# Causal masking of the self-attention scores moved from TensorE to a VectorE add-and-min pass, with negated queries and the matching changes in the query split and the exponential

A Trainium2 kernel in raw Bass, reviewed for correctness before it was run.

## The reference

~~~python
import numpy as np
import jax
import jax.numpy as jnp
def _softmax(x, axis=-1):
    return jax.nn.softmax(x, axis=axis)
def _gelu(x):
    return jax.nn.gelu(x, approximate=True)
def _silu(x):
    return jax.nn.silu(x)
def _sigmoid(x):
    return jax.nn.sigmoid(x)
def _layernorm(x, axis=-1, eps=1e-05):
    m = jnp.mean(x, axis=axis, keepdims=True)
    v = jnp.var(x, axis=axis, keepdims=True)
    return (x - m) / jnp.sqrt(v + eps)
def _scatter_add(tgt, idx, src, axis=0):
    return tgt.at[idx].add(src)
def _segment_sum(src, seg, n):
    return jax.ops.segment_sum(src, seg, n)
kernel_name = 'mk_decoder_preln_d1_seqx_r4_344046'
def setup_inputs(seed: int=0):
    np.random.seed(seed)
    _w = jnp.asarray
    def _rec_inputs():
        import jax
        import jax.numpy as jnp
        _rk = jax.random.key(seed)
        x = -0.000125 + 0.9999 * jax.random.normal(jax.random.fold_in(_rk, 1), (8, 512, 256), jnp.float32)
        _lenS = 512 - jax.random.randint(jax.random.fold_in(_rk, 7), (8,), 0, max(1, 512 // 4) + 1, jnp.int32)
        _lenS2 = 512 - jax.random.randint(jax.random.fold_in(_rk, 8), (8,), 0, max(1, 512 // 4) + 1, jnp.int32)
        _ctx_1024P = jax.random.normal(jax.random.fold_in(_rk, 11), (8, 16, 256), jnp.float32)
        _ctx_1024c = jax.random.dirichlet(jax.random.fold_in(_rk, 511), 0.3 * jnp.ones((16,), jnp.float32), (8, 512))
        _ctx_1024t = jnp.einsum('bsk,bkd->bsd', _ctx_1024c, _ctx_1024P)
        _ctx_1024t = _ctx_1024t * jax.lax.rsqrt(jnp.mean(jnp.square(_ctx_1024t)) + 1e-12) * 0.953939
        ctx_1024 = -1.52775e-05 + 0.999936 * (_ctx_1024t + 0.3 * jax.random.normal(jax.random.fold_in(_rk, 611), (8, 512, 256), jnp.float32))
        return (x, ctx_1024)
    x, ctx_1024 = _rec_inputs()
    def _L0_attn_setup():
        import jax, jax.numpy as jnp
        import numpy as np
        NUM_HEADS = 16
        key = jax.random.key(seed)
        ks = jax.random.split(key, 5)
        B, N, C = (2, 512, 256)
        x = jax.random.normal(ks[0], (B, N, C), dtype=jnp.float32)
        s_in = 1.0 / np.sqrt(C)
        Wq = jax.random.normal(ks[1], (C, 2 * C), dtype=jnp.float32) * s_in
        Wk = jax.random.normal(ks[2], (C, 2 * C), dtype=jnp.float32) * s_in
        Wv = jax.random.normal(ks[3], (C, 2 * C), dtype=jnp.float32) * s_in
        Wo = jax.random.normal(ks[4], (2 * C, C), dtype=jnp.float32) * (1.0 / np.sqrt(2 * C))
        return {'x': x, 'Wq': Wq, 'Wk': Wk, 'Wv': Wv, 'Wo': Wo}
    _L0_attn_all = _L0_attn_setup()
    _L0_attn_in = {k: v for k, v in _L0_attn_all.items() if k in ('Wq', 'Wk', 'Wv', 'Wo')}
    del _L0_attn_all
    def _L0_xattn_setup():
        import jax, jax.numpy as jnp
        import numpy as np
        import math
        NHEADS = 16
        CAUSAL = True
        NEG_INF = -1e+18
        key = jax.random.key(seed)
        kq, kk, kv = jax.random.split(key, 3)
        B, S, D = (4, 2048, 256)
        q = jax.random.normal(kq, (B, S, D), dtype=jnp.float32)
        k = jax.random.normal(kk, (B, S, D), dtype=jnp.float32)
        v = jax.random.normal(kv, (B, S, D), dtype=jnp.float32)
        return {'q': q, 'k': k, 'v': v}
    _L0_xattn_all = _L0_xattn_setup()
    _L0_xattn_in = {k: v for k, v in _L0_xattn_all.items() if k in ()}
    del _L0_xattn_all
    def _L0_ffn_setup():
        import jax, jax.numpy as jnp
        import numpy as np
        INT4_QMAX = 7.0
        def simulate_quantize_int4(w):
            scale = jnp.max(jnp.abs(w)) / INT4_QMAX
            q = jnp.clip(jnp.round(w / scale), -8.0, 7.0)
            return q * scale
        key = jax.random.key(seed)
        k_x, k_w, k_bias, k_a, k_b = jax.random.split(key, 5)
        d_in, features, rank = (256, 256, 16)
        x = jax.random.normal(k_x, (4, 2048, d_in), dtype=jnp.float32)
        kernel = jax.random.normal(k_w, (d_in, features), dtype=jnp.float32)
        bias = jax.random.normal(k_bias, (features,), dtype=jnp.float32)
        a = jax.random.normal(k_a, (d_in, rank), dtype=jnp.float32) * (1.0 / np.sqrt(d_in))
        b = jax.random.normal(k_b, (rank, features), dtype=jnp.float32) * 0.01
        return {'x': x, 'kernel': kernel, 'bias': bias, 'a': a, 'b': b}
    _L0_ffn_all = _L0_ffn_setup()
    _L0_ffn_in = {k: v for k, v in _L0_ffn_all.items() if k in ('kernel', 'bias', 'a', 'b')}
    del _L0_ffn_all
    return {'x': x, 'ctx_1024': ctx_1024, 'L0_attn_Wq': _L0_attn_in['Wq'], 'L0_attn_Wk': _L0_attn_in['Wk'], 'L0_attn_Wv': _L0_attn_in['Wv'], 'L0_attn_Wo': _L0_attn_in['Wo'], 'L0_ffn_kernel': _L0_ffn_in['kernel'], 'L0_ffn_bias': _L0_ffn_in['bias'], 'L0_ffn_a': _L0_ffn_in['a'], 'L0_ffn_b': _L0_ffn_in['b']}
def reference(x, ctx_1024, L0_attn_Wq, L0_attn_Wk, L0_attn_Wv, L0_attn_Wo, L0_ffn_kernel, L0_ffn_bias, L0_ffn_a, L0_ffn_b):
    import jax
    import jax.numpy as jnp
    def _L0_attn_ref(x, Wq, Wk, Wv, Wo):
        import jax, jax.numpy as jnp
        import numpy as np
        NUM_HEADS = 16
        B, N, C = x.shape
        H = NUM_HEADS
        hd = C // H
        def proj(W):
            return (x @ W).reshape(B, N, H, 2 * hd).transpose(0, 2, 1, 3)
        q = proj(Wq)
        k = proj(Wk)
        v = proj(Wv)
        q_r, q_i = (q[..., :hd], q[..., hd:])
        k_r, k_i = (k[..., :hd], k[..., hd:])
        v_r, v_i = (v[..., :hd], v[..., hd:])
        scores = (jnp.einsum('bhnd,bhmd->bhnm', q_r, k_r) + jnp.einsum('bhnd,bhmd->bhnm', q_i, k_i)) / jnp.sqrt(jnp.float32(hd))
        causal = jnp.tril(jnp.ones((N, N), dtype=bool))
        scores = jnp.where(causal[None, None], scores, -jnp.inf)
        probs = jax.nn.softmax(scores, axis=-1)
        out_r = jnp.einsum('bhnm,bhmd->bhnd', probs, v_r)
        out_i = jnp.einsum('bhnm,bhmd->bhnd', probs, v_i)
        out = jnp.concatenate([out_r, out_i], axis=-1)
        out = out.transpose(0, 2, 1, 3).reshape(B, N, 2 * C)
        return out @ Wo
    def _L0_xattn_ref(q, k, v):
        import jax, jax.numpy as jnp
        import numpy as np
        import math
        NHEADS = 16
        CAUSAL = True
        NEG_INF = -1e+18
        B, S, D = q.shape
        hd = D // NHEADS
        qh = q.reshape(B, S, NHEADS, hd)
        kh = k.reshape(B, S, NHEADS, hd)
        vh = v.reshape(B, S, NHEADS, hd)
        scores = jnp.einsum('bsqd,bskd->bsqk', qh, kh) / math.sqrt(hd)
        if CAUSAL:
            mask = jnp.tril(jnp.ones((NHEADS, NHEADS), dtype=bool))
            scores = jnp.where(mask, scores, jnp.asarray(NEG_INF, scores.dtype))
        attn = jax.nn.softmax(scores, axis=-1)
        out = jnp.einsum('bsqk,bskd->bsqd', attn, vh)
        return out.reshape(B, S, D)
    def _L0_ffn_ref(x, kernel, bias, a, b):
        import jax, jax.numpy as jnp
        import numpy as np
        INT4_QMAX = 7.0
        def simulate_quantize_int4(w):
            scale = jnp.max(jnp.abs(w)) / INT4_QMAX
            q = jnp.clip(jnp.round(w / scale), -8.0, 7.0)
            return q * scale
        w = simulate_quantize_int4(kernel)
        y = jnp.einsum('bsd,df->bsf', x, w) + bias
        lora = jnp.einsum('bsr,rf->bsf', jnp.einsum('bsd,dr->bsr', x, a), b)
        return y + lora
    x = x + _L0_attn_ref(_layernorm(x, axis=-1), L0_attn_Wq, L0_attn_Wk, L0_attn_Wv, L0_attn_Wo)
    x = x + _L0_xattn_ref(_layernorm(x, axis=-1), ctx_1024, ctx_1024)
    x = x + _L0_ffn_ref(_layernorm(x, axis=-1), L0_ffn_kernel, L0_ffn_bias, L0_ffn_a, L0_ffn_b)
    return x
_drawn_inputs = setup_inputs
def setup_inputs(seed=0):
    import zlib
    import numpy as np
    out = dict(_drawn_inputs(seed))
    spreads = {}
    factors = {'L0_ffn_a': 8.0, 'L0_ffn_b': 8.0}
    for name, (base, spread) in spreads.items():
        noise = np.random.default_rng([zlib.crc32(name.encode()), seed]).standard_normal(out[name].shape)
        drawn = base * np.exp(spread * noise) if base else spread * noise
        out[name] = jnp.asarray(drawn.astype(out[name].dtype))
    for name, factor in factors.items():
        out[name] = (out[name] * factor).astype(out[name].dtype)
    return out
~~~

## The kernel before

This version passed the check below.

Parts that the change does not touch are left out, as marked.

~~~python
from contextlib import ExitStack
import concourse.bass as bass
from concourse import mybir
F32 = mybir.dt.float32
F32R = mybir.dt.float32r
BF16 = mybir.dt.bfloat16
ALU = mybir.AluOpType
ACT = mybir.ActivationFunctionType
AX_X = mybir.AxisListType.X
P = 128
MASKED = -1.0e30
EPS = 1e-5
QMAX = 7.0
ROUND = 1.5 * 2.0 ** 23
class Count:
    def __init__(self):
        self.total = 0
    def up(self, n=1):
        self.total += n
        return self.total
    def now(self, back=0):
        return self.total - back
# ... lines 23 to 25 left out
def decoder_layer(nc, x, ctx_in, wq, wk, wv, wo, ffn_w, ffn_bias, ffn_a, ffn_b, out):
    N_BATCH, T, C = x.shape
    W = wq.shape[1]
    NH = 16
    D = W // NH
    HD = C // NH
    G = 4
    NG = NH // G
    NT = T // P
    CC = C // P
    RANK = ffn_a.shape[1]
    SLOTS = 2
    STACK = 3 * D
    SCALE = float(HD) ** -0.5
    assert D * G == P and D == 32 and NG == 4 and NT == 4 and CC == 2 and HD == 16 and T == 512
    UNITS = 10
    SHIFT = 1
    LN_PARTS = 2
    STACK_DMAS = 6
    RING = 4
    LAG, KEEP_LAG = 3, 4
    CHUNKS = NH // 4
    COFF = [4 * 4 * HD * (j * (j + 1) // 2) for j in range(CHUNKS + 1)]
# ... lines 49 to 53 left out
    with ExitStack() as ctx:
        def sb(name, shape, dt=F32):
            return ctx.enter_context(nc.sbuf_tensor(name, shape, dt))
        def psum(name, shape, dt=F32):
            return ctx.enter_context(nc.psum_tensor(name, shape, dt))
        def sem(name):
            return ctx.enter_context(nc.semaphore(name))
# ... lines 61 to 73 left out
        wo_sb = sb("wo_sb", [P, NG, C])
        neg_max = sb("neg_max", [P, 2, G, NT])
        row_sum = sb("row_sum", [P, 2, G, NT])
        row_inv = sb("row_inv", [P, G, NT])
# ... lines 78 to 93 left out
        head_scores = sb("head_scores", [P, NH, NH])
        head_probs = sb("head_probs", [P, NH, NH])
        head_max = sb("head_max", [P, NH])
        head_sum = sb("head_sum", [P, NH])
        head_inv = sb("head_inv", [P, NH])
        head_out = sb("head_out", [P, C])
        ln_raw = sb("ln_raw", [P, 3, NT, 6])
        touched = sb("touched", [P, 3, 1])
        ln_mv = sb("ln_mv", [P, 3, NT, 2])
        ln_var = sb("ln_var", [P, 3, NT])
        ln_rstd = sb("ln_rstd", [P, 3, NT])
        ln_negm = sb("ln_negm", [P, 3, NT])
        ln_bias = sb("ln_bias", [P, 3, NT])
        ident = sb("ident", [P, P])
        ident_b = sb("ident_b", [P, P], BF16)
        mask_q = sb("mask_q", [P, P], BF16)
        ones = sb("ones", [P, P])
        minus_half, minus_one, eps = sb("minus_half", [P, NT]), sb("minus_one", [P, NT]), sb("eps", [P, NT])
        head_mask = sb("head_mask", [P, NH, NH], BF16)
        bias_bc = sb("bias_bc", [P, C])
        scal = sb("scal", [P, 8])
        end_spare = sb("end_spare", [P, 3 * C])
        flat = prod[:, :, :].rearrange("p a n -> p (a n)")
        w_raw = flat[:, 0:CC * 3 * W].rearrange("p (c n) -> p c n", c=CC)
        fw_raw = flat[:, CC * 3 * W:CC * 3 * W + CC * C].rearrange("p (c n) -> p c n", c=CC)
        fw_q = flat[:, CC * 3 * W + CC * C:CC * 3 * W + 2 * CC * C].rearrange("p (c n) -> p c n", c=CC)
        a_raw = x2n[:, 0, 0:CC * RANK].rearrange("p (c r) -> p c r", c=CC)
        a_t = x2n[0:RANK, 1, 0:C]
        b_raw = x2n[0:RANK, 2, 0:C]
        bias_row = x2n[0:1, 3, 0:C]
        max_line = x2[0:1, 0, 0:P]
        score_bank = [psum(f"score_bank{n}", [P, T]) for n in range(3)]
        turn_bank = [psum(f"turn_bank{n}", [P, T]) for n in range(2)]
        misc = [psum(f"misc{n}", [P, T]) for n in range(2)]
        acc_bank = psum("acc_bank", [P, T])
        w_loaded, wo_loaded, small_loaded = sem("w_loaded"), sem("wo_loaded"), sem("small_loaded")
# ... lines 130 to 140 left out
        x2t_psum, x2t_hi_ready, x2t_ready = sem("x2t_psum"), sem("x2t_hi_ready"), sem("x2t_ready")
        qk_psum, qk_hi_ready, qk_lo_ready = sem("qk_psum"), sem("qk_hi_ready"), sem("qk_lo_ready")
        v_psum, v_ready = sem("v_psum"), sem("v_ready")
        stacked, scored, max_taken = sem("stacked"), sem("scored"), sem("max_taken")
        exp_done, turned, probs_kept, pv_done = sem("exp_done"), sem("turned"), sem("probs_kept"), sem("pv_done")
        acc_saved = sem("acc_saved")
# ... lines 147 to 154 left out
                                                  sem("hpv_sum"), sem("h_out"))
        last_x_loaded = sem("last_x_loaded")
        end_preset, end_turned = sem("end_preset"), sem("end_turned")
        end_qk_vector, end_qk_pool, end_qk_sum = sem("end_qk_vector"), sem("end_qk_pool"), sem("end_qk_sum")
        end_shifted, end_exp, end_normal = sem("end_shifted"), sem("end_exp"), sem("end_normal")
        end_pv_vector, end_pv_pool, end_pv_sum = sem("end_pv_vector"), sem("end_pv_pool"), sem("end_pv_sum")
        end_added, last_wo, last_x1 = sem("end_added"), sem("last_wo"), sem("last_x1")
        last_ln1_stats, last_ln1_scale, last_x1n = sem("last_ln1_stats"), sem("last_ln1_scale"), sem("last_x1n")
        end_ln2_stats, end_ln2_scale, end_x2n = sem("end_ln2_stats"), sem("end_ln2_scale"), sem("end_x2n")
        end_x2t_psum, end_x2t_hi, end_x2t_lo = sem("end_x2t_psum"), sem("end_x2t_hi"), sem("end_x2t_lo")
        end_y_psum, end_y, first_y_stored = sem("end_y_psum"), sem("end_y"), sem("first_y_stored")
        x2_ready, x1_kept, yb_ready = sem("x2_ready"), sem("x1_kept"), sem("yb_ready")
        block = ctx.enter_context(nc.Block())
        def query_units():
            for h in range(G):
                yield [(h, 3, 0, T)], (3 * P, 1, 0)
            for h in range(G):
                yield [(h, 2, 0, 3 * P), (h, 0, 3 * P, P)], (2 * P, 2, P)
            for h in range(0, G, 2):
                yield [(h, 1, 0, 2 * P), (h + 1, 1, 2 * P, 2 * P)], (P, 2, 2 * P)
        QUERY_UNITS = list(query_units())
        assert len(QUERY_UNITS) == UNITS
        def turned_place(n):
            if n < G:
                return probs_t[:, n, :, 3 * P:4 * P]
            if n < 2 * G:
                return probs_t[:, n - G, :, 2 * P:3 * P]
            h = 2 * (n - 2 * G)
            return probs_t[:, h:h + 2, 0:2, P:2 * P]
        VALUE_PARTS = [(0, 0, P, T, P), (0, 3, 2 * P, 3 * P, 0), (1, 1, P, T, P), (2, 2, 2 * P, T, 2 * P),
                       (3, 3, 3 * P, T, 3 * P)]
        def stages(i, g):
            def group(ahead):
                b, n = divmod(g + ahead, NG)
                return (b, n) if ok(i + b) else None
            return {"C": group(0), "A": group(1), "N": group(-1)}
        def values_pair(i, g):
            if g == 3 and ok(i + 1):
                return 0
            return 1 if g == 0 and ok(i) else None
        def tiles(i, g):
            def tile(back):
                b, t = divmod(g - back, NT)
                return (b - 1, t) if ok(i + b - 1) else None
            return tile(2), tile(3), tile(4)
        def score_products(engine, t, chunks):
            for j in chunks:
                keys = 4 * (j + 1)
                last = engine.tensor_tensor(
                    qk_prod[:, COFF[j]:COFF[j + 1]].rearrange("p (q k d) -> p q k d", q=4, d=HD),
                    x1n[:, t, 4 * j * HD:4 * (j + 1) * HD].rearrange("p (q o d) -> p q o d", o=1, d=HD)
                    .to_broadcast([P, 4, keys, HD]),
                    ctx_sb[:, t, 0:keys * HD].rearrange("p (o k d) -> p o k d", o=1, d=HD)
                    .to_broadcast([P, 4, keys, HD]), ALU.mult)
            return last
        LAST = N_BATCH - 1
        END_TILES = range(1, 2 * NT)
        END_HALVES = range(6)
        POOL_DIMS, VECTOR_DIMS = (12, HD), ((0, 6), (6, 12))
        POOL_KEYS, VECTOR_KEYS = (2, 3), (0, 1)
        KOFF = [16 * HD * 4 * j - 4 * 4 * HD * (j * (j - 1) // 2) for j in range(CHUNKS + 1)]
        PAIRS = COFF[-1] // HD
# ... lines 217 to 267 left out
        def _(sp):
# ... lines 269 to 282 left out
            def body(i):
                for g in range(NG):
# ... lines 285 to 292 left out
                    if st["A"]:
                        s = st["A"][1] % SLOTS
                        wait(sp, scored, n_free.up(UNITS) - UNITS * SLOTS)
                        def stack(to, n, part):
                            sp.dma_start(to[n * D:(n + 1) * D, s, :, :].bitcast(F32),
                                         part[:, :].bitcast(F32)).then_inc(stacked, 16)
                        sp.wait_ge(qk_hi_ready, n_hi.up())
                        stack(stack_q, 0, q_hi)
                        stack(stack_q, 2, q_hi)
                        sp.wait_ge(qk_lo_ready, n_lo.up())
                        stack(stack_q, 1, q_lo)
                        sp.wait_ge(qk_hi_ready, n_hi.up())
                        stack(stack_k, 0, k_hi)
                        stack(stack_k, 1, k_hi)
# ... lines 307 to 329 left out
        def _(pe):
# ... lines 331 to 337 left out
            n_unit, n_turned, n_group, n_attn = Count(), Count(), Count(), Count()
            def take(bank, reader, count):
                for s, total in readers[bank]:
                    wait(pe, s, total)
                count.up()
                readers[bank][:] = [(reader, count.total)]
                return misc[bank]
            def mm(*args, **kw):
                return nc.tensor.matmul(*args, **kw)
            def split_terms(a_hi, a_lo, b_hi, b_lo):
# ... lines 348 to 363 left out
            def ffn_scale():
                bank = take_for_setup(0, setup_dve, 3)
                pe.wait_ge(setup_dve, 2)
                mm(bank[:, 0:1], ones[0:1, 0:P], scal[0:1, 1:2], start=True, stop=True).then_inc(setup_pe, 1)
            def ffn_bias_rows():
                bank = take_for_setup(1, setup_act, 2)
                mm(bank[:, 0:C], ones[0:1, 0:P], bias_row, start=True, stop=True).then_inc(setup_pe, 1)
            def ffn_low_rank():
                bank = take_for_setup(1, wf_hi_ready, 1)
                pe.wait_ge(setup_act, 1)
                for c in range(CC):
                    last = mm(bank[:, c * C:(c + 1) * C], a_t[:, c * P:(c + 1) * P], b_raw, start=True, stop=True)
                last.then_inc(setup_pe, 1)
            def transpose_tokens(src, sem_out, c, which, reader, count):
                bank = take(which, reader, count)
                for t in range(NT):
                    last = nc.tensor.transpose(bank[:, t * P:(t + 1) * P], src[:, t, c * P:(c + 1) * P], ident[:, :])
                last.then_inc(sem_out, 1)
            def project_qk(g, which):
                bank = take(1 - which, qk_lo_ready, r_lo)
                n = 0
                for c in range(CC):
                    for wpart, xpart in split_terms(w_hi, w_lo, xt_hi, xt_lo):
                        last = mm(bank[:, :], wpart[:, c, which * W + g * P:which * W + (g + 1) * P],
                                  xpart[:, c, :], start=(n == 0), stop=(n == 5))
                        n += 1
                last.then_inc(qk_psum, 1)
            def project_v(pair, half):
                bank = take(1, v_ready, r_v)
                for t in range(2):
                    tok = (2 * half + t) * P
                    n = 0
                    for c in range(CC):
                        for wpart, xpart in split_terms(w_hi, w_lo, xt_hi, xt_lo):
                            last = mm(bank[:, t * 2 * P:(t + 1) * 2 * P], xpart[:, c, tok:tok + P],
                                      wpart[:, c, 2 * W + pair * 2 * P:2 * W + (pair + 1) * 2 * P],
                                      start=(n == 0), stop=(n == 5))
                            n += 1
                last.then_inc(v_psum, 1)
            def score_unit(n, slot):
                wait(pe, exp_done, n_unit.up() - 3)
                bank = score_bank[(n_unit.total - 1) % 3]
                parts, (col, count, step) = QUERY_UNITS[n]
                for k, (h, blk, at, width) in enumerate(parts):
                    mm(bank[:, at:at + width], stack_q[0:STACK, slot, h, blk * P:(blk + 1) * P],
                       stack_k[0:STACK, slot, h, 0:width], start=(k == 0), stop=False, skip_group_check=True)
                if count == 1:
                    o, m = bank[:, col:col + P], mask_q[:, :]
                else:
                    o = bank[:, :].rearrange("p (a n) -> p a n", n=P)[:, col // P:col // P + step // P + 1:step // P, :]
                    m = mask_q[:, None, :].to_broadcast([P, 2, P])
                mm(o, ident_b[:, :], m, start=False, stop=True, skip_group_check=True).then_inc(scored, 1)
            def turn_unit():
                pe.wait_ge(exp_done, n_turned.up())
                wait(pe, probs_kept, n_turned.total - 2)
                unit = n_turned.total - 1
                for j in range(NT):
                    last = nc.tensor.transpose(turn_bank[unit % 2][:, j * P:(j + 1) * P],
                                               probs[:, unit % RING, j * P:(j + 1) * P], ident[:, :])
                last.then_inc(turned, 1)
            def attend(group):
                pe.wait_ge(probs_kept, UNITS * n_group.up())
                wait(pe, acc_saved, n_group.total - 1)
                if group % 2 == 0:
                    pe.wait_ge(v_ready, n_v.up(2))
                for k, (blk, row, c0, c1, q0) in enumerate(VALUE_PARTS):
                    for h in range(G):
                        last = mm(acc_bank[h * D:(h + 1) * D, q0:q0 + c1 - c0], values[:, group, blk, h * D:(h + 1) * D],
                                  probs_t[:, h, row, c0:c1], start=(k == 0), stop=(k == len(VALUE_PARTS) - 1),
                                  skip_group_check=True)
                last.then_inc(pv_done, 1)
            def spread_inverses():
                pe.wait_ge(inv_spread, n_group.total)
                bank = take(0, attn_ready, r_attn)
                for t in range(NT):
                    last = mm(bank[:, t * P:(t + 1) * P], inv_wide[:, t, :], ident[:, :], start=True, stop=True)
                last.then_inc(inv_psum, 1)
            def output_projection(half):
                bank = take(1 - half, x1_added, r_x1)
                for t in range(2):
                    for k in range(NG):
                        last = mm(bank[:, t * C:(t + 1) * C],
                                  attn_t[:, k, (2 * half + t) * P:(2 * half + t + 1) * P],
                                  wo_sb[:, k, :], start=(k == 0), stop=(k == NG - 1))
# ... lines 448 to 624 left out
        def _(act):
# ... lines 626 to 634 left out
            def layernorm(which, src, dst, part):
                if part == 0:
                    act.wait_ge(ln_scale[which], n_ln[which].up())
                for t in (2 * part, 2 * part + 1):
                    last = nc.scalar.activation(dst[:, t, :], src[:, t, :], ACT.Identity,
                                                bias=ln_bias[:, which, t:t + 1], scale=ln_rstd[:, which, t:t + 1])
                last.then_inc(ln_done[which], 1)
            nc.scalar.preload_act_table_set("natural_log_exp_and_others")
# ... lines 643 to 648 left out
            def keep_values(pair, half):
# ... lines 650 to 652 left out
                copy(values[:, 2 * pair:2 * pair + 2, 2 * half:2 * half + 2, :],
                     misc[1][:, :].rearrange("p (t s n) -> p s t n", t=2, s=2)).then_inc(v_ready, 1)
            def other_weights():
                copy(w_hi[:, :, 2 * W:], w_raw[:, :, 2 * W:]).then_inc(w_hi_ready, 1)
                for which in (0, 1):
                    for c in range(CC):
                        last = copy(other_rows(by_row(w_hi, c), which), other_rows(by_head(w_raw, c), which))
                last.then_inc(w_hi_ready, 1)
            def exponential(n, group):
                act.wait_ge(max_taken, n_unit.up())
                unit = n_unit.total - 1
                wait(act, turned, n_unit.total - RING)
                if n == 0:
                    wait(act, inv_ready, unit // UNITS - 1)
                ring = group % 2
                for h, blk, at, width in QUERY_UNITS[n][0]:
                    last = nc.scalar.activation(probs[:, unit % RING, at:at + width],
                                                score_bank[unit % 3][:, at:at + width], ACT.Exp,
                                                bias=neg_max[:, ring, h, blk:blk + 1],
                                                accum_out=row_sum[:, ring, h, blk:blk + 1])
                last.then_inc(exp_done, 1)
            def keep_turned(n):
                act.wait_ge(turned, n_kept.up())
                unit = n_kept.total - 1
                if n == 0:
                    wait(act, pv_done, unit // UNITS)
                src = turn_bank[unit % 2][:, :]
                place = turned_place(n)
                if n < 2 * G:
                    src = src.rearrange("p (b q) -> p b q", q=P)
                else:
                    src = src.rearrange("p (h b q) -> p h b q", b=2, q=P)
                copy(place, src).then_inc(probs_kept, 1)
            def keep_acc():
# ... lines 687 to 689 left out
            def widen_inverses():
                act.wait_ge(inv_ready, n_wide.up())
                wait(act, inv_psum, n_wide.total - 1)
                copy(inv_wide[:, :, :].rearrange("p t (h d) -> p t h d", d=D),
                     row_inv[:, :, :].rearrange("p h t -> p t h")[:, :, :, None].to_broadcast([P, NT, G, D])
                     ).then_inc(inv_spread, 1)
            def body(i):
                for g in range(NG):
                    st = stages(i, g)
                    scored_tile, attended, added = tiles(i, g)
                    pair = values_pair(i, g)
                    for n in range(UNITS):
                        if st["A"] and n in (1, 2):
                            act.wait_ge(qk_psum, n_qk.up())
                            if n == 1:
                                wait(act, stacked, n_staged.up(16 * STACK_DMAS) - 16 * STACK_DMAS)
                                nc.scalar.activation(q_hi[:, :], misc[1][:, :], ACT.Identity,
                                                     scale=SCALE).then_inc(qk_hi_ready, 1)
                            else:
                                copy(k_hi[:, :], misc[0][:, :]).then_inc(qk_hi_ready, 1)
                        if g == 2 and ok(i + 1) and n in (3, 5):
                            act.wait_ge(xt_psum, n_xt.up())
                            copy(xt_hi[:, n // 2 - 1, :], misc[1][:, :]).then_inc(xt_hi_ready, 1)
                        if st["N"] and n == 5:
                            keep_acc()
                        if pair is not None and n in (6, 8):
                            keep_values(pair, n // 2 - 3)
                        if g == 1 and ok(i - 3) and n in (8, 9):
                            act.wait_ge(x2t_psum, n_x2t.up())
                            copy(x2t_hi[:, n - 8, :], misc[9 - n][:, :]).then_inc(x2t_hi_ready, 1)
                        if st["C"]:
                            exponential(n, st["C"][1])
                        if st["N"] and n < KEEP_LAG or st["C"] and n >= KEEP_LAG:
# ... lines 723 to 737 left out
                        if attended and n == 3:
                            act.wait_ge(h_shifted, n_shift.up())
                            nc.scalar.activation(head_probs[:, :, :], head_probs[:, :, :], ACT.Exp,
                                                 scale=SCALE).then_inc(h_exp, 1)
                        if g == 1 and ok(i - 1) and n in (5, 6):
                            if n == 5:
# ... lines 744 to 747 left out
                        if (i, g) == (0, 1) and n == 9:
                            act.wait_ge(setup_pe, 2)
                            copy(a_t, misc[1][0:RANK, 0:C]).then_inc(setup_act, 1)
                        if (i, g) == (0, 2) and n == 9:
                            act.wait_ge(setup_pe, 4)
                            copy(bias_bc[:, :], misc[1][:, 0:C]).then_inc(setup_act, 1)
            def turn_context(u):
                if u < NT:
# ... lines 756 to 774 left out
            def end_exponential(u):
# ... lines 776 to 782 left out
                wait(act, end_pv_pool, u - 2)
                nc.scalar.activation(end_probs[u % 2], src, ACT.Exp, scale=SCALE).then_inc(end_exp, 1)
            def end_layernorm2(v):
                if v < 2:
# ... lines 787 to 796 left out
            def end_high_part(v):
                act.wait_ge(end_x2t_psum, v + 1)
                act.wait_ge(y_psum, CC * (N_BATCH - 3))
                wait(act, end_y_psum, v - 1)
                copy(turned_half(x2t_hi, v), misc[v % 2][:, :].rearrange("p (c t) -> p c t", c=CC)).then_inc(end_x2t_hi, 1)
            for i in range(-1, N_BATCH):
                body(i)
# ... lines 804 to 836 left out
        def _(dve):
# ... lines 838 to 861 left out
            def ffn_largest():
                dve.wait_ge(small_loaded, 64)
                fw_flat = fw_raw.rearrange("p c n -> p (c n)")
                vec.tensor_reduce(scal[:, 0:1], fw_flat, axis=AX_X, op=ALU.max,
                                  apply_absolute_value=True).then_inc(setup_dve, 1)
            def ffn_scale():
                dve.wait_ge(setup_pe, 1)
                vec.tensor_reduce(scal[0:1, 1:2], misc[0][0:1, 0:P], axis=AX_X, op=ALU.max).then_inc(setup_dve, 1)
            def ffn_inverse():
                dve.wait_ge(setup_pe, 3)
                own(vec.tensor_scalar(scal[:, 2:3], misc[0][:, 0:1], 1.0 / QMAX, None, ALU.mult))
                vec.reciprocal(scal[:, 3:4], scal[:, 2:3]).then_inc(setup_dve, 1)
            def ffn_weights(n):
                if n == 1:
                    dve.wait_ge(setup_dve, 3)
                    own(vec.tensor_scalar(fw_q, fw_raw, scal[:, 3:4], None, ALU.mult))
                if n == 2:
                    own(vec.tensor_scalar(fw_q, fw_q, ROUND, None, ALU.add))
                if n == 3:
                    own(vec.tensor_scalar(fw_q, fw_q, -ROUND, None, ALU.add))
                if n == 4:
                    own(vec.tensor_scalar(fw_q, fw_q, -QMAX - 1.0, QMAX, ALU.max, ALU.min))
                if n == 5:
                    own(vec.tensor_scalar(fw_q, fw_q, scal[:, 2:3], None, ALU.mult))
                if n == 9:
                    dve.wait_ge(setup_pe, 5)
                    own(vec.tensor_tensor(fw_q, fw_q, misc[1][:, :].rearrange("p (c n) -> p c n", c=CC), ALU.add))
                    vec.tensor_copy(wf_hi[:, :, :], fw_q).then_inc(wf_hi_ready, 1)
                if n == 9:
# ... lines 891 to 896 left out
                    last = vec.bn_stats(ln_raw[:, which, t, :], src[:, t, :])
                if part == 0:
                    return
                last.then_inc(dve_own, 1)
                dve.wait_ge(dve_own, n_own.up())
                vec.tensor_copy(touched[:, which, :], ln_raw[:, which, 0, 0:1])
                for t in range(NT):
                    last = vec.bn_aggr(ln_mv[:, which, t, :], ln_raw[:, which, t, :])
                last.then_inc(ln_stats[which], 1)
            def take_max(n, group):
                dve.wait_ge(scored, n_unit.up())
                unit = n_unit.total - 1
                if n == 0:
                    wait(dve, exp_done, UNITS * (unit // UNITS - 1))
                ring, bank = group % 2, score_bank[unit % 3]
                if n < 2 * G:
                    for h, blk, at, width in QUERY_UNITS[n][0]:
                        last = vec.tensor_reduce(neg_max[:, ring, h, blk:blk + 1], bank[:, at:at + width], axis=AX_X,
                                                 op=ALU.max, negate=True)
                else:
                    h = 2 * (n - 2 * G)
                    last = vec.tensor_reduce(neg_max[:, ring, h:h + 2, 1],
                                             bank[:, :].rearrange("p (s k) -> p s k", k=2 * P), axis=AX_X,
                                             op=ALU.max, negate=True)
                last.then_inc(max_taken, 1)
            def low_part(which):
                dve.wait_ge(qk_hi_ready, n_hi.up())
                if which == 0:
                    last = vec.scalar_tensor_tensor(q_lo[:, :], misc[1][:, :], SCALE, f32(q_hi[:, :]), ALU.mult,
                                                    ALU.subtract)
                else:
                    last = vec.tensor_tensor(k_lo[:, :], misc[0][:, :], f32(k_hi[:, :]), ALU.subtract)
                last.then_inc(qk_lo_ready, 1)
            def invert_sums(group):
                dve.wait_ge(exp_done, UNITS * n_inv.up())
                wait(dve, inv_spread, n_inv.total - 1)
                vec.reciprocal(row_inv[:, :, :], row_sum[:, group % 2, :, :]).then_inc(inv_ready, 1)
            def low_tokens(c, which):
                dve.wait_ge(x2t_hi_ready, n_x2t.up())
                vec.tensor_tensor(x2t_lo[:, c, :], misc[which][:, :], f32(x2t_hi[:, c, :]),
                                  ALU.subtract).then_inc(x2t_ready, 1)
            def normalise(group):
                dve.wait_ge(acc_saved, n_group.up())
                dve.wait_ge(inv_psum, n_group.total)
                vec.tensor_tensor(attn_t[:, group, :], acc_sb[:, :], misc[0][:, :], ALU.mult).then_inc(attn_ready, 1)
            def sum_products(out, products, chunks):
                for j in chunks:
                    last = vec.tensor_reduce(out(j), products(j), axis=AX_X, op=ALU.add)
                return last
            def head_maxima():
                dve.wait_ge(h_masked, n_max.up())
                vec.tensor_reduce(head_max[:, :], head_probs[:, :, :], axis=AX_X, op=ALU.max).then_inc(h_max, 1)
            def score_sums(chunks):
                return sum_products(
# ... lines 951 to 956 left out
            def tile_inverses():
                dve.wait_ge(h_exp, n_exp.up())
                own(vec.tensor_reduce(head_sum[:, :], head_probs[:, :, :], axis=AX_X, op=ALU.add))
                wait(dve, hpv_prod, n_norm.up() - 1)
                last = vec.reciprocal(head_inv[:, :], head_sum[:, :])
                last.then_inc(h_inv, 1)
            def add_to_x1(half):
                dve.wait_ge(wo_psum, n_wo.up())
                v = x1[:, 2 * half:2 * half + 2, :]
                vec.tensor_tensor(v, v, misc[1 - half][:, :].rearrange("p (t c) -> p t c", c=C),
                                  ALU.add).then_inc(x1_added, 1)
            def body(i):
                for g in range(NG):
                    st = stages(i, g)
                    scored_tile, attended, added = tiles(i, g)
                    for n in range(UNITS):
# ... lines 973 to 1013 left out
                        if added and n == 6:
# ... lines 1015 to 1017 left out
                            dve.wait_ge(hpv_sum, n_pv.now())
                            vec.tensor_tensor(x2[:, t, :], x2[:, t, :], head_out[:, :], ALU.add).then_inc(x2_ready, 1)
                        if scored_tile and n == 6:
                            score_sums((2,))
# ... lines 1022 to 1031 left out
                        if g == 2 and ok(i - 3) and n in (8, 9):
# ... lines 1033 to 1037 left out
                            vec.tensor_tensor(v, v, misc[1 - half][:, :].rearrange("p (t c) -> p t c", c=C),
                                              ALU.add).then_inc(y_ready, 1)
                        if (i, g) == (0, 1) and n == 0:
                            ffn_largest()
# ... lines 1042 to 1092 left out
            def end_normalise(u):
# ... lines 1094 to 1097 left out
                vec.tensor_tensor(probs_u, probs_u, head_inv[:, :, None].to_broadcast([P, NH, NH]),
                                  ALU.mult).then_inc(end_normal, 1)
                dve.wait_ge(end_normal, u)
                wait(dve, end_pv_sum, u - 1)
                for j in VECTOR_KEYS:
                    end_value_products(vec, u, j).then_inc(end_pv_vector, 1)
            def end_add(u):
                dve.wait_ge(end_pv_sum, u)
                vec.tensor_tensor(end_x2(u), end_x2(u), value_sum_bank[:, 0:C], ALU.add).then_inc(end_added, 1)
            def end_statistics(v):
                if v in (2, 3):
# ... lines 1109 to 1117 left out
            def end_result(v):
# ... lines 1119 to 1123 left out
                vec.tensor_tensor(end_out(v), end_tokens(v),
                                  end_y_bank[v % 2][:, :].rearrange("p (t c) -> p t c", c=C),
                                  ALU.add).then_inc(end_y, 1)
            dve.wait_ge(x_loaded, n_x.up(16))
            ln_statistics(0, x_in, 0)
# ... lines 1129 to 1174 left out
        def _(pool):
# ... lines 1176 to 1182 left out
            n_x2, n_stored = Count(), Count()
            gp = nc.gpsimd
            def own(ins):
                ins.then_inc(pool_own, 1)
                pool.wait_ge(pool_own, n_own.up())
            def ln_coefficients(which):
                pool.wait_ge(ln_stats[which], n_stats[which].up())
                wait(pool, ln_done[which], n_scaled[which].up(LN_PARTS) - LN_PARTS)
                own(gp.tensor_tensor(ln_var[:, which, :], ln_mv[:, which, :, 1], eps[:, :], ALU.add))
                gp.tensor_tensor(ln_negm[:, which, :], ln_mv[:, which, :, 0], minus_one[:, :], ALU.mult)
                own(gp.tensor_tensor(ln_rstd[:, which, :], ln_var[:, which, :], minus_half[:, :], ALU.pow))
                gp.tensor_tensor(ln_bias[:, which, :], ln_negm[:, which, :], ln_rstd[:, which, :],
                                 ALU.mult).then_inc(ln_scale[which], 1)
            gp.memset(ones[:, :], 1.0)
            gp.memset(ident[:, :], 0.0)
            gp.memset(mask_q[:, :], 0.0)
            gp.memset(head_mask[:, :, :], 0.0)
            gp.memset(minus_half[:, :], -0.5)
            gp.memset(minus_one[:, :], -1.0)
            gp.memset(eps[:, :], EPS)
            own(gp.memset(head_scores[:, :, :], 0.0))
            ln_coefficients(0)
            own(gp.affine_select(out=ident[:, :], in_=ident[:, :], compare_op=ALU.not_equal, fill=1.0, base=0,
                                 pattern=[[-1, P]], channel_multiplier=1))
            gp.affine_select(out=mask_q[:, :], in_=mask_q[:, :], compare_op=ALU.is_ge, fill=MASKED, base=0,
                             pattern=[[-1, P]], channel_multiplier=1)
            gp.affine_select(out=head_mask[:, :, :], in_=head_mask[:, :, :], compare_op=ALU.is_ge, fill=MASKED,
                             base=0, pattern=[[1, NH], [-1, NH]], channel_multiplier=0)
            gp.tensor_copy(ident_b[:, :], ident[:, :]).then_inc(const_ready, 1)
            def shift_scores():
                pool.wait_ge(h_max, n_max.up())
                gp.tensor_tensor(head_probs[:, :, :], head_probs[:, :, :],
                                 head_max[:, :, None].to_broadcast([P, NH, NH]), ALU.subtract).then_inc(h_shifted, 1)
            def body(i):
                for g in range(NG):
                    scored_tile, attended, added = tiles(i, g)
                    if scored_tile:
                        t = scored_tile[1]
                        if t == 0:
                            pool.wait_ge(ln_done[1], n_x1n.up(LN_PARTS))
# ... lines 1223 to 1251 left out
                    if scored_tile:
                        pool.wait_ge(hqk_sum, n_sum.up())
                        wait(pool, hpv_prod, n_attended.up() - 1)
                        gp.tensor_tensor(head_probs[:, :, :], head_scores[:, :, :], head_mask[:, :, :],
                                         ALU.add).then_inc(h_masked, 1)
                    if g == 3 and ok(i - 2):
                        ln_coefficients(2)
# ... lines 1259 to 1262 left out
                        gp.tensor_tensor(y_sb[:, :, :], x2[:, :, :],
                                         bias_bc[:, None, :].to_broadcast([P, NT, C]), ALU.add).then_inc(yb_ready, 1)
            def half_coefficients(which, half, done):
                part = slice(2 * half, 2 * half + 2)
# ... lines 1267 to 1269 left out
                gp.tensor_tensor(ln_bias[:, which, part], ln_negm[:, which, part], ln_rstd[:, which, part],
                                 ALU.mult).then_inc(done, 1)
            def last_coefficients1(half):
                pool.wait_ge(last_ln1_stats, half + 1)
# ... lines 1274 to 1295 left out
            shift_scores()
            gp.memset(end_shift, MASKED).then_inc(end_preset, 1)
            pool.wait_ge(hqk_sum, n_sum.now())
            end_pool_scores(2)
# ... lines 1300 to 1314 left out
INPUTS = ["x", "ctx_1024", "L0_attn_Wq", "L0_attn_Wk", "L0_attn_Wv", "L0_attn_Wo",
          "L0_ffn_kernel", "L0_ffn_bias", "L0_ffn_a", "L0_ffn_b"]
def kernel(**inputs):
# ... lines 1318 to 1322 left out
    for name in INPUTS:
        a = np.ascontiguousarray(inputs[name])
        arrays[f"in_{name}"] = a
        args.append(nc.dram_tensor(f"in_{name}", a.shape, mybir.dt.from_np(a.dtype), kind="ExternalInput").ap())
    shape = inputs["x"].shape
    result = nc.dram_tensor("out_0", shape, F32, kind="ExternalOutput").ap()
# ... lines 1329 to 1332 left out
~~~

## The change

The change removes the extra masking matmul from every score unit. Queries are scaled by `-SCALE`, so the banks hold negated scores. One VectorE `tensor_tensor_reduce` per part adds a `+1e30` causal tile in place and takes the row minimum, which is already the bias that the softmax needs. The exponential then runs with `scale=-1.0`, and a single `causal` tile of width `T`, sliced from the right, serves every part width.

~~~diff
--- before.py
+++ after.py
@@ -105,9 +105,9 @@
         ln_negm = sb("ln_negm", [P, 3, NT])
         ln_bias = sb("ln_bias", [P, 3, NT])
         ident = sb("ident", [P, P])
         ident_b = sb("ident_b", [P, P], BF16)
-        mask_q = sb("mask_q", [P, P], BF16)
+        causal = sb("causal", [P, T], BF16)
         ones = sb("ones", [P, P])
         minus_half, minus_one, eps = sb("minus_half", [P, NT]), sb("minus_one", [P, NT]), sb("eps", [P, NT])
         head_mask = sb("head_mask", [P, NH, NH], BF16)
         bias_bc = sb("bias_bc", [P, C])
@@ -166,13 +166,13 @@
         x2_ready, x1_kept, yb_ready = sem("x2_ready"), sem("x1_kept"), sem("yb_ready")
         block = ctx.enter_context(nc.Block())
         def query_units():
             for h in range(G):
-                yield [(h, 3, 0, T)], (3 * P, 1, 0)
+                yield [(h, 3, 0, T)]
             for h in range(G):
-                yield [(h, 2, 0, 3 * P), (h, 0, 3 * P, P)], (2 * P, 2, P)
+                yield [(h, 2, 0, 3 * P), (h, 0, 3 * P, P)]
             for h in range(0, G, 2):
-                yield [(h, 1, 0, 2 * P), (h + 1, 1, 2 * P, 2 * P)], (P, 2, 2 * P)
+                yield [(h, 1, 0, 2 * P), (h + 1, 1, 2 * P, 2 * P)]
         QUERY_UNITS = list(query_units())
         assert len(QUERY_UNITS) == UNITS
         def turned_place(n):
             if n < G:
@@ -402,18 +402,12 @@
                 last.then_inc(v_psum, 1)
             def score_unit(n, slot):
                 wait(pe, exp_done, n_unit.up() - 3)
                 bank = score_bank[(n_unit.total - 1) % 3]
-                parts, (col, count, step) = QUERY_UNITS[n]
-                for k, (h, blk, at, width) in enumerate(parts):
-                    mm(bank[:, at:at + width], stack_q[0:STACK, slot, h, blk * P:(blk + 1) * P],
-                       stack_k[0:STACK, slot, h, 0:width], start=(k == 0), stop=False, skip_group_check=True)
-                if count == 1:
-                    o, m = bank[:, col:col + P], mask_q[:, :]
-                else:
-                    o = bank[:, :].rearrange("p (a n) -> p a n", n=P)[:, col // P:col // P + step // P + 1:step // P, :]
-                    m = mask_q[:, None, :].to_broadcast([P, 2, P])
-                mm(o, ident_b[:, :], m, start=False, stop=True, skip_group_check=True).then_inc(scored, 1)
+                for h, blk, at, width in QUERY_UNITS[n]:
+                    last = mm(bank[:, at:at + width], stack_q[0:STACK, slot, h, blk * P:(blk + 1) * P],
+                              stack_k[0:STACK, slot, h, 0:width], start=True, stop=True, skip_group_check=True)
+                last.then_inc(scored, 1)
             def turn_unit():
                 pe.wait_ge(exp_done, n_turned.up())
                 wait(pe, probs_kept, n_turned.total - 2)
                 unit = n_turned.total - 1
@@ -664,12 +658,12 @@
                 wait(act, turned, n_unit.total - RING)
                 if n == 0:
                     wait(act, inv_ready, unit // UNITS - 1)
                 ring = group % 2
-                for h, blk, at, width in QUERY_UNITS[n][0]:
+                for h, blk, at, width in QUERY_UNITS[n]:
                     last = nc.scalar.activation(probs[:, unit % RING, at:at + width],
                                                 score_bank[unit % 3][:, at:at + width], ACT.Exp,
-                                                bias=neg_max[:, ring, h, blk:blk + 1],
+                                                bias=neg_max[:, ring, h, blk:blk + 1], scale=-1.0,
                                                 accum_out=row_sum[:, ring, h, blk:blk + 1])
                 last.then_inc(exp_done, 1)
             def keep_turned(n):
                 act.wait_ge(turned, n_kept.up())
@@ -703,9 +697,9 @@
                             act.wait_ge(qk_psum, n_qk.up())
                             if n == 1:
                                 wait(act, stacked, n_staged.up(16 * STACK_DMAS) - 16 * STACK_DMAS)
                                 nc.scalar.activation(q_hi[:, :], misc[1][:, :], ACT.Identity,
-                                                     scale=SCALE).then_inc(qk_hi_ready, 1)
+                                                     scale=-SCALE).then_inc(qk_hi_ready, 1)
                             else:
                                 copy(k_hi[:, :], misc[0][:, :]).then_inc(qk_hi_ready, 1)
                         if g == 2 and ok(i + 1) and n in (3, 5):
                             act.wait_ge(xt_psum, n_xt.up())
@@ -908,22 +902,17 @@
                 unit = n_unit.total - 1
                 if n == 0:
                     wait(dve, exp_done, UNITS * (unit // UNITS - 1))
                 ring, bank = group % 2, score_bank[unit % 3]
-                if n < 2 * G:
-                    for h, blk, at, width in QUERY_UNITS[n][0]:
-                        last = vec.tensor_reduce(neg_max[:, ring, h, blk:blk + 1], bank[:, at:at + width], axis=AX_X,
-                                                 op=ALU.max, negate=True)
-                else:
-                    h = 2 * (n - 2 * G)
-                    last = vec.tensor_reduce(neg_max[:, ring, h:h + 2, 1],
-                                             bank[:, :].rearrange("p (s k) -> p s k", k=2 * P), axis=AX_X,
-                                             op=ALU.max, negate=True)
+                for h, blk, at, width in QUERY_UNITS[n]:
+                    v = bank[:, at:at + width]
+                    last = vec.tensor_tensor_reduce(v, v, causal[:, T - width:T], 1.0, 3.0e38, ALU.add, ALU.min,
+                                                    neg_max[:, ring, h, blk:blk + 1])
                 last.then_inc(max_taken, 1)
             def low_part(which):
                 dve.wait_ge(qk_hi_ready, n_hi.up())
                 if which == 0:
-                    last = vec.scalar_tensor_tensor(q_lo[:, :], misc[1][:, :], SCALE, f32(q_hi[:, :]), ALU.mult,
+                    last = vec.scalar_tensor_tensor(q_lo[:, :], misc[0][:, :], -SCALE, f32(q_hi[:, :]), ALU.mult,
                                                     ALU.subtract)
                 else:
                     last = vec.tensor_tensor(k_lo[:, :], misc[0][:, :], f32(k_hi[:, :]), ALU.subtract)
                 last.then_inc(qk_lo_ready, 1)
@@ -1194,18 +1183,18 @@
                 gp.tensor_tensor(ln_bias[:, which, :], ln_negm[:, which, :], ln_rstd[:, which, :],
                                  ALU.mult).then_inc(ln_scale[which], 1)
             gp.memset(ones[:, :], 1.0)
             gp.memset(ident[:, :], 0.0)
-            gp.memset(mask_q[:, :], 0.0)
+            gp.memset(causal[:, :], 0.0)
             gp.memset(head_mask[:, :, :], 0.0)
             gp.memset(minus_half[:, :], -0.5)
             gp.memset(minus_one[:, :], -1.0)
             gp.memset(eps[:, :], EPS)
             own(gp.memset(head_scores[:, :, :], 0.0))
             ln_coefficients(0)
             own(gp.affine_select(out=ident[:, :], in_=ident[:, :], compare_op=ALU.not_equal, fill=1.0, base=0,
                                  pattern=[[-1, P]], channel_multiplier=1))
-            gp.affine_select(out=mask_q[:, :], in_=mask_q[:, :], compare_op=ALU.is_ge, fill=MASKED, base=0,
+            gp.affine_select(out=causal[:, T - P:T], in_=causal[:, T - P:T], compare_op=ALU.is_ge, fill=-MASKED, base=0,
                              pattern=[[-1, P]], channel_multiplier=1)
             gp.affine_select(out=head_mask[:, :, :], in_=head_mask[:, :, :], compare_op=ALU.is_ge, fill=MASKED,
                              base=0, pattern=[[1, NH], [-1, NH]], channel_multiplier=0)
             gp.tensor_copy(ident_b[:, :], ident[:, :]).then_inc(const_ready, 1)
~~~

## The check

The check is the build for the chip, then a run in the instruction-level simulator with its race detector on. The run must end, and the outputs must be finite and agree with the reference within bounds. The ways it can end:

A. it passes
B. a data race: two accesses to the same memory (SBUF, PSUM or DRAM) that nothing orders, a PSUM bank conflict among them
C. a semaphore race: a wait that different increments can meet, or an increment or clear that is not ordered with a wait and can change what the wait sees
D. deadlock or hang: instructions wait on each other for ever, whether the build finds the cycle, the simulator stops, or the run times out
E. NaN or inf turns up in an output or on the way
F. wrong values: finite, but they differ from the reference by more than the check allows
G. a read of memory that was never written or still holds another tile's data, or an access out of bounds
H. the build refuses the kernel: no space, an operand or instruction that the hardware rules do not allow, or a check of the builder such as low-precision accumulation
I. the chip stops the program with an error

## The review, before the run

**Negated softmax.** The bank holds s' = -score, plus 1e30 where masked. The minimum of s' is -max(score). `ACT.Exp` with `scale=-1.0` and that bias gives exp(score - max), and masked entries become exp(-1e30) = 0. Safe.

**Mask placement.** `causal[:, T - width:T]` puts the triangle on the last 128 columns of each part. Block 3 has width 4P, block 2 has 3P, block 1 has 2P and block 0 has P, so the diagonal block is always last. The `is_ge` select keeps key <= query and fills `-MASKED` = +1e30 elsewhere. Safe.

**Mask readiness.** VectorE now reads `causal` without its own wait on `const_ready`. It reaches `take_max` through `scored`, which TensorE raises only after transposes that need `ident`. The select on `causal` precedes the Pool instruction that raises `const_ready`. Ordered transitively.

**Score banks.** The two parts of a unit both use `start=True` in one bank. The second clears only written-bits, not data, and nothing accumulates afterwards; `project_v` already shares a bank this way. VectorE rewrites the bank in place before `max_taken`, ScalarE reads after it, and TensorE returns after `exp_done` three units later. Safe.

**Operands.** `tensor_tensor_reduce` takes one PSUM input and one SBUF input and writes fp32 to PSUM, which is allowed. `scored`, `max_taken` and `exp_done` still rise once per unit. The visible uses of `QUERY_UNITS[n]` follow the new tuple shape.

**Query split: least trust.** `project_qk` takes `take(1 - which, qk_lo_ready, r_lo)`, so queries (`which` = 0) land in `misc[1]` and keys in `misc[0]`. ScalarE still forms `q_hi` from `misc[1]` and `k_hi` from `misc[0]`. The new `low_part(0)` reads `misc[0][:, :], -SCALE, f32(q_hi[:, :])`. That is the key bank; the old line read `misc[1]`.

Ordering of that read: `low_part(0)` waits only on `qk_hi_ready` for the query. ScalarE raises it after one `qk_psum` increment, that of the query projection. Nothing there covers the key projection, which raises the next `qk_psum`.

In the other direction, `take(0, ...)` before the key projection waits for the recorded readers of bank 0. The query's `qk_lo_ready` count is recorded on bank 1. TensorE is therefore free to write `misc[0]` while VectorE reads it.

The first group, at i = -1 and g = 3, shows it without help from other waits. `st["C"]` is None there, so no `scored` wait can order VectorE behind TensorE by accident. After the query projection ends, ScalarE spends about 0.6 µs on 512 columns of `q_hi`. In that time TensorE can start its six 512-column key matmuls into `misc[0]`. VectorE then reads the same bank on all partitions in mid-accumulation. This is an unordered read and write, and also a PSUM bank collision as the Trainium skill's PSUM page describes it.

Later writers of bank 0 are covered, because `low_part(1)` follows on VectorE and raises the `qk_lo_ready` count that bank 0 records.

If the accesses happened to be ordered, the values would still be wrong. With the finished key projection in `misc[0]`, `q_lo` = -SCALE·k - q_hi. The stacked product is then q_hi·k_hi + q_lo·k_hi + q_hi·k_lo, which is about -SCALE·k·k instead of -SCALE·q·k. Attention would be far outside any bound. If VectorE read before the first key matmul, the bank could be unwritten.

With the race detector on, the unordered pair on `misc[0]` should be reported before outputs are compared.

Chances: A 2%, B 76%, C 1%, D 1%, E 2%, F 13%, G 3%, H 2%, I 0%.

Forecast: B

## The result

The version failed with a data race.

~~~text
PsumBankConflict: PSUM bank conflict (core 0): DVE READ(misc0) and the earlier PE WRITE(misc0) both use PSUM bank 5, partitions 0-31, and nothing orders them: the earlier instruction is PE instruction #17 and engine DVE is only synchronized with PE instructions through #14. Two engines may not access one 2048-byte PSUM bank within the same 32-partition quadrant at the same time, reads included and whether or not their bytes overlap (here partitions 0-127 on PE and 0-127 on DVE): the bank is one single-ported RAM per partition and the hardware does not arbitrate. On trn2 the NEFF runs to completion and NRT reports TRAINIUM_NC_ERROR_TYPE_PSUM_COLLISION (NRT_EXEC_COMPLETED_WITH_ERR, code 1004), a colliding read can return corrupted data and a colliding Activation or DVE write is mostly dropped; measured for every pairing of a PE write, an Activation read or write and a DVE read or write in one block, clean across quadrants and across banks. Order the two with a semaphore wait, or put them on different banks. (neuron-cc's scheduler fences such pairs, in a pass concourse does not run; Tile serializes the accesses to each PSUM bank.)
Prior Instruction I-538 :  PE Matmult out=[dt.float32@misc0_set:[[512, 128], [1, 512]]] in=[dt.float32r@xt_hi_set:[[1024, 128], [1, 512]], dt.float32r@w_lo_set+512:[[3072, 128], [1, 128]]] start_tensor_calc=False stop_tensor_calc=False tile_size=(128, 128) tile_position=(0, 0) 
Current Instruction I-8587 : DVE TensorScalarPtr wait:S[qk_hi_ready]>=1 out=[dt.float32r@q_lo_set:[[512, 128], [1, 512]]] in=[dt.float32@misc0_set:[[512, 128], [1, 512]], -0.25, dt.float32@q_hi_set:[[512, 128], [1, 512]]] op0=AluOpType.mult reverse0=False op1=AluOpType.subtract reverse1=False apply_transpose=False is_tensor_scalar_addr=False is_scalar_tensor_tensor=True is_tensor_tensor_scan=False negate_second_output=False  update:S[qk_lo_ready]++1
~~~

## The repair

A later version passed the same check. Against the failing version:

~~~diff
--- before.py
+++ after.py
@@ -905,19 +905,19 @@
                 ring, bank = group % 2, score_bank[unit % 3]
                 for h, blk, at, width in QUERY_UNITS[n]:
                     v = bank[:, at:at + width]
                     last = vec.tensor_tensor_reduce(v, v, causal[:, T - width:T], 1.0, 3.0e38, ALU.add, ALU.min,
                                                     neg_max[:, ring, h, blk:blk + 1])
                 last.then_inc(max_taken, 1)
             def low_part(which):
                 dve.wait_ge(qk_hi_ready, n_hi.up())
                 if which == 0:
-                    last = vec.scalar_tensor_tensor(q_lo[:, :], misc[0][:, :], -SCALE, f32(q_hi[:, :]), ALU.mult,
+                    last = vec.scalar_tensor_tensor(q_lo[:, :], misc[1][:, :], -SCALE, f32(q_hi[:, :]), ALU.mult,
                                                     ALU.subtract)
                 else:
                     last = vec.tensor_tensor(k_lo[:, :], misc[0][:, :], f32(k_hi[:, :]), ALU.subtract)
                 last.then_inc(qk_lo_ready, 1)
             def invert_sums(group):
                 dve.wait_ge(exp_done, UNITS * n_inv.up())
                 wait(dve, inv_spread, n_inv.total - 1)
                 vec.reciprocal(row_inv[:, :, :], row_sum[:, group % 2, :, :]).then_inc(inv_ready, 1)
             def low_tokens(c, which):
~~~

## Why

**The faulty line.** In `low_part`, the query branch became `last = vec.scalar_tensor_tensor(q_lo[:, :], misc[0][:, :], -SCALE, f32(q_hi[:, :]), ALU.mult,`. Before the change it read `misc[1]`. The sign flip was intended. The bank change breaks the pairing with the producer.

**Which bank holds what.** `project_qk` runs `bank = take(1 - which, qk_lo_ready, r_lo)`. With `which` = 0 the query projection goes to `misc[1]`, and with `which` = 1 the key projection goes to `misc[0]`. ScalarE agrees: `q_hi` comes from `misc[1]` and `k_hi` from `misc[0]`. Of the query's two readers, the low part now reads the key bank.

**Order of events.**
1. TensorE finishes the query projection in `misc[1]` and raises `qk_psum`.
2. ScalarE waits for that increment, writes `q_hi` and raises `qk_hi_ready`.
3. TensorE may go on to the key projection. Its `take(0, ...)` waits for the readers recorded on bank 0. The query's `qk_lo_ready` count is recorded on bank 1, so that wait does not cover the read of `misc[0]` in `low_part(0)`.
4. VectorE passes its first `qk_hi_ready` wait and reads `misc[0]`.

**Match with the message.** The reader has `wait:S[qk_hi_ready]>=1` and the immediate -0.25. That is `-SCALE` with HD = 16, so this is the first `low_part(0)`. The writer's stationary operand is `w_lo_set+512`. With W = 512, the offset `which * W + g * P` gives 512 for `which` = 1 and g = 0, which is the key projection of group 0 with c = 0. Both start and stop flags are False, so it lies inside the six-matmul accumulation. VectorE is synchronized with TensorE only through #14 and the write is #17. This fits #14 being the last query matmul, although the listing does not number the instructions.

**The repair.** Its single changed line puts `misc[1]` back and keeps `-SCALE`. VectorE now reads the bank whose writer is covered by `qk_psum` and then `qk_hi_ready`. The next writer of `misc[1]` waits on the `qk_lo_ready` count that `take` recorded for that bank.

This cures the fault: it removes the unordered pair, and it also makes `q_lo` the remainder of the query. A wait for the key projection alone would quiet this report and leave `q_lo` = -SCALE·k - q_hi, which is wrong (not run).

The `causal` tile, the in-place `tensor_tensor_reduce` with `ALU.min`, `scale=-1.0` in the exponential, the `start=True, stop=True` score matmuls and the new tuples in `QUERY_UNITS` have nothing to do with it. All remain in the version that passed.

**Not settled.** The run stopped at the first conflict, so neither the wrong values nor the later trips were observed.

## On a chip

Yes, it would do harm: the Trainium skill's PSUM page says the hardware does not arbitrate two engines on one bank and quadrant, that the run ends with status 1004 and that colliding reads mostly get wrong data. Apart from the collision, the code takes the query's low part from the key bank, so the scores would be wrong however the timing fell; no chip run is shown.

## The review in hindsight

The review was right, and the step that decided it was to derive the banks from `take(1 - which, qk_lo_ready, r_lo)` and hold every reader against them. That showed `low_part(0)` as the only reader on the wrong bank.

It then checked ordering in both directions: `qk_hi_ready` carries only the query's `qk_psum` increment, and the key projection's `take(0, ...)` does not wait for a reader recorded on bank 1. It also picked the first group, where `st["C"]` is None, so that no `scored` wait could order the pair by accident. The report names that access, with `qk_hi_ready` at 1 and the key weights of group 0.

Working out the values separately was useful: it showed wrong results under any order, and so why the choice lay between B and F, with the race detector deciding.

One closure was thinner than it reads. The readiness of `causal` was argued through transposes that need `ident`, but the wait on `const_ready` was not quoted. The repaired version passed with that ordering unchanged.

## What to carry to other kernels

When an edit touches an operand of a double-banked stage, derive the bank from the producer's own index expression and compare every reader with it, the high-part and low-part readers together. A helper that records readers per bank protects only the bank it was told about, so a read of the sibling bank can be unordered with that bank's writer, as it was here. When such a race is found, also ask whether the data would be right if it were ordered; if not, another wait alone is no cure.
